# A change to a kernel

A Trainium2 kernel in raw Bass. Each change is traced through the code before it is run; then its result is given, and at the end why.

## The inputs

The reference program's inputs, by name, type and shape:

~~~text
x: float32 [32, 64, 256]
ctx_1024: float32 [32, 1601, 256]
L0_xattn_Wq: float32 [256, 256]
L0_xattn_bq: float32 [256]
L0_xattn_Wk: float32 [256, 256]
L0_xattn_bk: float32 [256]
L0_xattn_Wv: float32 [256, 256]
L0_xattn_bv: float32 [256]
L0_xattn_gamma: float32 [256]
L0_xattn_beta: float32 [256]
L0_attn_w_kv: float32 [256, 512]
L0_attn_w_q: float32 [128, 256]
L0_attn_b_q: float32 [128]
L0_attn_w_out: float32 [256, 256]
L0_attn_b_out: float32 [256]
L0_ffn_router_w: float32 [16, 256]
L0_ffn_router_bias: float32 [16]
L0_ffn_up_proj: float32 [16, 256, 128]
L0_ffn_gate_proj: float32 [16, 256, 128]
L0_ffn_down_proj: float32 [16, 128, 256]
L0_ffn_sh_gate: float32 [256, 256]
L0_ffn_sh_up: float32 [256, 256]
L0_ffn_sh_down: float32 [256, 256]
~~~

## The kernel

This version passes the check below. Parts that the changes do not touch are left out, as marked.

~~~python
from contextlib import ExitStack
import concourse.bass as bass
from concourse import mybir
def perceiver_layer(nc, t, out):
    fp32 = mybir.dt.float32
    i32 = mybir.dt.int32
    u32 = mybir.dt.uint32
    ALU = mybir.AluOpType
    ACT = mybir.ActivationFunctionType
    AX = mybir.AxisListType
    x_in, ctx_in = t["x"], t["ctx_1024"]
    NL, NB, D = x_in.shape
    KEYS = ctx_in.shape[1]
    P = 128
    DH = D // P
    TOK = NL * NB
    PAIRS = TOK // P
    KT = KEYS // P
    TAIL = KEYS - KT * P
    KB = -(-KEYS // 512)
    KW = [min(512, KEYS - 512 * kb) for kb in range(KB)]
    LN_EPS = 1e-5
    TG = 2 * (2 * (KB - 1) + 1)
    TGH = TG // 2
    PH = KB // 2
    PV_LATE = 6
    RING = 3
    QD = t["L0_attn_w_q"].shape[0]
    HEADS = 16
    HD = QD // HEADS
    DV = D // HEADS
    NP = NL // 2 + 1
    Q_SCALE = float(DV) ** -0.5
    NG = TOK // P
    GB = P // NL
    CHUNKS = (4, 5, 5, 2)
    ROWS = 4
    KV_RING = 4
    HG = 6
    GROUPS = [(h, min(HG, HEADS - h)) for h in range(0, HEADS, HG)]
    NE, _, HID = t["L0_ffn_up_proj"].shape
    TOPK = 2
    NK = NG * TOPK
    SLOTS = (TOPK * TOK + NE * (P - 1)) // P
    NOWHERE = TOPK * TOK
    ROW = D + 1
    cross = ExitStack()
    with cross:
        def sb(name, shape, dt=fp32):
            return cross.enter_context(nc.sbuf_tensor(name, shape, dt))
        def sem(name):
            return cross.enter_context(nc.semaphore(name))
        bank = [cross.enter_context(nc.psum_tensor(f"bank{n}", [P, 512], fp32)) for n in range(8)]
        mid = nc.dram_tensor("mid", [TOK, 2 * D], fp32).ap()
        rows_dram = nc.dram_tensor("rows_by_expert", [SLOTS * P, ROW], fp32).ap()
        y_dram = nc.dram_tensor("expert_out", [TOPK * TOK, D], fp32).ap()
# ... lines 57 to 118 left out
        UT = sb("UT", [P, DH, P])
# ... lines 120 to 181 left out
        S = bank[0:KB]
        T = bank[4:6]
        U = bank[6]
        M = bank[7]
# ... lines 186 to 290 left out
        before_done = sem("before_done")
        gap_ready = sem("gap_ready")
        gap_exp = sem("gap_exp")
        gap_sum_ready = sem("gap_sum_ready")
        mix_ready = sem("mix_ready")
        tiles_step = sem("tiles_step")
        first_ready = sem("first_ready")
        place_step = sem("place_step")
        place_ready = sem("place_ready")
        expert_step = sem("expert_step")
        dest_ready = sem("dest_ready")
        scattered = sem("scattered")
        shared_up_done = sem("shared_up_done")
        shared_silu = sem("shared_silu")
        shared_hid_ready = sem("shared_hid_ready")
        shared_done = sem("shared_done")
        shared_added = sem("shared_added")
        rowT_done = sem("rowT_done")
        rowT_copied = sem("rowT_copied")
        dest_copied = sem("dest_copied")
        gu_done = sem("gu_done")
        silu_done = sem("silu_done")
        hid_ready = sem("hid_ready")
        hidT_done = sem("hidT_done")
        hidT_copied = sem("hidT_copied")
        down_done = sem("down_done")
        y_ready = sem("y_ready")
        mixed_ready = sem("mixed_ready")
        out_ready = sem("out_ready")
        written = sem("written")
        kv_loaded = [sem(f"kv_loaded{r}") for r in range(KV_RING)]
        row_loaded = [sem(f"row_loaded{r}") for r in range(ROWS)]
        y_sent = [sem(f"y_sent{r}") for r in range(ROWS)]
        y_loaded = [sem(f"y_loaded{n}") for n in range(len(CHUNKS))]
        block = cross.enter_context(nc.Block())
        TGROUPS = [(kb, b, dh) for kb in range(KB - 1) for b in range(2) for dh in range(DH)] \
            + [(KB - 1, b, None) for b in range(2)]
        USES = [("T", n) for n in range(6)] + [("P", 0), ("T", 6), ("T", 7), ("P", 1)] \
            + [("T", n) for n in range(8, 12)] + [("P", 2), ("T", 12), ("T", 13), ("P", 3)]
        LATE_QUERIES = {1: (2, 0), 3: (2, 1), 5: (3, 0), 10: (3, 1)}
        def count_of(use, i):
            kind, n = USES[use]
            mine = sum(1 for m in range(use % 2, use + 1, 2) if USES[m][0] == kind)
            if kind == "T":
                return (t_dve if use % 2 else t_act), i * TGH + mine
            return (probT_dve if use % 2 else probT_act), (i - 1) * PH + mine
        def done_of(use, i):
            kind, n = USES[use]
            return (t_done, i * TG + (n + 1)) if kind == "T" else (probT_done, (i - 1) * KB + (n + 1))
        def copy_of(use):
            (kind, n), of = USES[use], T[use % 2]
            if kind == "P":
                rows, tiles = (P, 4) if n < KB - 1 else (TAIL, 1)
                return probT[0:rows, 4 * n:4 * n + tiles, :].rearrange("p a b -> p (a b)"), of[0:rows, 0:tiles * P]
            kb, b, dh = TGROUPS[n]
            if dh is None:
                return (ctxT[:, b, :, KT * P:KEYS],
                        of[:, 0:DH * P].rearrange("p (d k) -> p d k", d=DH)[:, :, 0:TAIL])
            return ctxT[:, b, dh, kb * 512:(kb + 1) * 512], of[:, :]
        @block.sync
        def _(sp):
            rows = x_in.rearrange("l b c -> (l b) c").rearrange("(i p) c -> p i c", p=P)
            for to, of in ((wq, "L0_xattn_Wq"), (wk, "L0_xattn_Wk")):
                sp.dma_start(to[:, :, :], t[of].rearrange("(k p) f -> p k f", p=P)).then_inc(qk_loaded, 16)
            for n in range(4):
                sp.dma_start(x_all[:, 4 * n:4 * n + 4, :], rows[:, 4 * n:4 * n + 4, :]).then_inc(x_loaded[n], 16)
            def load(i, r):
                pair = ctx_in[bass.ds(2 * i, 2)]
                sp.dma_start(ring[:, r, :, 0:KT, :].rearrange("p b k c -> p b (k c)"),
                             pair[:, 0:KT * P, :].rearrange("b (p k) c -> p b (k c)", k=KT)).then_inc(ctx_loaded[r], 16)
                sp.dma_start(ring[0:TAIL, r, :, KT, :],
                             pair[:, KT * P:KEYS, :].rearrange("b p c -> p b c")).then_inc(ctx_loaded[r], 16)
            def store(k):
                sp.wait_ge(n1_ready, k + 1)
                cols = mid.rearrange("(g q l) c -> l q g c", g=16, q=4)
                for b in range(2):
                    sp.dma_start(cols[bass.ds(2 * k + b, 1)].squeeze(0),
                                 stage[64 * b:64 * b + 64, :, :].rearrange("p a c -> p (a c)")).then_inc(stored, 16)
            sp.sem_inc(stored, 32)
# ... lines 370 to 394 left out
            def load_group(g, r):
                rows = mid[bass.ds(g * P, P)]
                sp.dma_start(kv_in[:, r, :], rows[:, D:2 * D]).then_inc(kv_loaded[r], 16)
                sp.dma_start(x1_all[:, bass.ds(g, 1), :].squeeze(1), rows[:, 0:D]).then_inc(kv_loaded[r], 16)
            def load_expert(e):
                for a, of in enumerate(("gate", "up")):
                    sp.dma_start(w_gu[:, bass.ds(e, 1), :, a * HID:(a + 1) * HID].squeeze(1),
                                 t[f"L0_ffn_{of}_proj"][bass.ds(e, 1)].squeeze(0).rearrange("(k p) h -> p k h", p=P))\
                        .then_inc(experts_loaded, 16)
                sp.dma_start(w_down[:, bass.ds(e, 1), :].squeeze(1), t["L0_ffn_down_proj"][bass.ds(e, 1)].squeeze(0))\
                    .then_inc(experts_loaded, 16)
            BLANKED = SLOTS // (NG - KV_RING)
            def blank_tiles(s, n):
                sp.dma_start(rows_dram[bass.ds(s * P, n * P)].rearrange("(s p) c -> p s c", p=P),
                             blank[:, :].unsqueeze(1).broadcast_to([P, n, ROW])).then_inc(blanked, 16)
# ... lines 410 to 422 left out
            def load_rows(s, r):
                sp.dma_start(row_in[:, r, :], rows_dram[bass.ds(s * P, P), :]).then_inc(row_loaded[r], 16)
# ... lines 425 to 453 left out
        def _(pool):
# ... lines 455 to 488 left out
            for n in range(4):
                part = slice(4 * n, 4 * n + 4)
                pool.wait_ge(x_mv_ready, 4 * n + 4)
                pool.tensor_scalar(x_var[:, part], x_mv[:, part, 1], LN_EPS, None, ALU.add).then_inc(x_var_ready, 1)
                pool.wait_ge(x_var_ready, n + 1)
                pool.tensor_tensor(x_rstd[:, part], x_var[:, part], m_half[:, part], ALU.pow).then_inc(x_rstd_ready, 1)
            def take_q(i, first=False):
                pool.wait_ge(qT_copied, 2 if first else 8)
                pool.tensor_copy(q_now[:, :, :], qT_all[:, :, bass.ds(i * P, P)]).then_inc(q_now_ready, 1)
            def deviation(k, n):
                pool.wait_ge(mv_ready, 2 * k + (n + 1))
                pool.tensor_tensor(var[:, n:n + 1], mv[:, n, 1:2], eps[:, :], ALU.add).then_inc(var_ready, 1)
                pool.wait_ge(var_ready, 2 * k + (n + 1))
                pool.tensor_tensor(rstd[:, n:n + 1], var[:, n:n + 1], m_half[:, 0:1], ALU.pow).then_inc(rstd_ready, 1)
# ... lines 503 to 524 left out
            def keys_by_head(g):
                pool.wait_ge(k2_copied, g + 1)
                pool.tensor_tensor(k_blk, k_T.unsqueeze(2).broadcast_to([P, GB, HEADS, NP]),
                                   k_mask[:, :].unsqueeze(1).unsqueeze(3).broadcast_to([P, GB, HEADS, NP]),
                                   ALU.mult).then_inc(k_blk_ready, 1)
            def deviation2(k):
                pool.wait_ge(mv2_ready, k + 1)
                pool.tensor_tensor(var[:, 0:1], mv[:, 0, 1:2], eps[:, :], ALU.add).then_inc(var2_ready, 1)
                pool.wait_ge(var2_ready, k + 1)
                pool.tensor_tensor(rstd[:, 0:1], var[:, 0:1], m_half[:, 0:1], ALU.pow).then_inc(rstd2_ready, 1)
            def copy_rows(k):
                pool.wait_ge(n2_ready, k + 1)
                pool.tensor_copy(n2_second[:, bass.ds(k, 1), 0:D].squeeze(1), n2_now).then_inc(n2b_ready, 1)
            def with_bias(g):
                pool.wait_ge(xnT2_done, g + 1)
                pool.tensor_tensor(x1_all[:, bass.ds(g, 1), :].squeeze(1), x1_all[:, bass.ds(g, 1), :].squeeze(1),
                                   bout_b[:, :], ALU.add).then_inc(x1b_ready, 1)
            def turn(i, ahead=True, back3=True, back4=True):
                if ahead:
                    with_bias(i)
                if back4:
                    copy_rows(i - 4)
                if ahead:
                    keys_by_head(i)
                if back3:
                    deviation2(i - 3)
            for k in range(TOPK):
                pool.iota(n2[k][:, :, D].bitcast(i32), pattern=[[P, NG]], base=k * TOK, channel_multiplier=1)\
                    .then_inc(dest_ready, 1)
            for i in range(4):
                turn(i, back3=i >= 3, back4=False)
            with pool.Fori(4, NG) as i:
                turn(i)
            for i in range(NG, NG + 4):
                turn(i, ahead=False, back3=i < NG + 3)
                if i == NG:
                    pool.wait_ge(x2_ready, NG - 3)
# ... lines 562 to 570 left out
            for g in range(NG):
                for k in range(TOPK):
                    c = g * TOPK + k
                    pool.indirect_dma_start(rows_dram, bass.IndirectOffsetOnAxis(ap=place_i[:, c:c + 1], axis=0),
                                            n2[k][:, g, :], None).then_inc(scattered, 16)
            def send(s, r):
                pool.wait_ge(y_ready, s + 1)
                pool.indirect_dma_start(y_dram, bass.IndirectOffsetOnAxis(ap=dest[:, s:s + 1], axis=0), y_sb[:, r, :], None,
                                        bounds_check=TOPK * TOK - 1, oob_is_err=False).then_inc(y_sent[r], 16)
            for n in range(SLOTS):
                send(n, n % ROWS)
        @block.scalar
        def _(act):
# ... lines 584 to 600 left out
            act.copy(bqk_col[:, :], bank[3][:, 300:300 + DH]).then_inc(wqk_copied, 1)
            act.copy(bk_row[:, :], bank[3][:, 0:D + 1]).then_inc(bk_row_copied, 1)
            act.wait_ge(wqk_copied, 2)
            def query_block(n, dc):
                act.wait_ge(qT_done, 2 * n + dc + 1)
                act.activation(qT_all[:, dc, 512 * n:512 * n + 512], bank[6 + dc][:, :], ACT.Identity,
                               bias=bqk_col[:, dc:dc + 1]).then_inc(qT_copied, 1)
            for n in range(4):
                for dh in range(DH):
                    act.wait_ge(xnT_done, n + 1)
                    act.copy(xnT[:, n % 2, dh, :], T[dh][:, :]).then_inc(xnT_copied, 1)
                if 1 <= n <= 2:
                    for dc in range(DH):
                        query_block(n - 1, dc)
            for m, to in enumerate((w_outT, sh_gateT, sh_upT, sh_downT)):
                act.wait_ge(prep_done, m + 1)
                act.copy(to[:, :, :].rearrange("p a b -> p (a b)"), bank[m][:, :]).then_inc(prep_copied, 1)
            def copy_out(i, use):
                act.wait_ge(*done_of(use, i))
                act.copy(*copy_of(use)).then_inc(count_of(use, i)[0], 1)
            def exps(i, kb):
                if kb == 0:
                    act.wait_ge(negmax_ready, i + 1)
                act.activation(prob[:, 512 * kb:512 * kb + KW[kb]], S[kb][:, 0:KW[kb]], ACT.Exp, bias=negmax[:, 0:1],
                               accum_out=sums[:, kb:kb + 1]).then_inc(exp_done, 1)
            def UT_evac(i):
                act.wait_ge(UT_done, i + 1)
                act.copy(UT[:, :, :].rearrange("p a b -> p (a b)"), M[:, 0:D]).then_inc(UT_copied, 1)
            def turn(i, ahead=True, back1=True, back2=True, also=None):
                for use in range(0, len(USES), 2):
                    if ahead if USES[use][0] == "T" else back1:
                        copy_out(i, use)
                    for after in (use, use + 1):
                        if also and after in also:
                            query_block(*also[after])
                    if back1 and 1 <= use // 2 <= KB:
                        exps(i - 1, use // 2 - 1)
                    if back2 and use == 10:
                        UT_evac(i - 2)
            turn(0, back1=False, back2=False, also=LATE_QUERIES)
            turn(1, back2=False)
            with act.Fori(2, PAIRS) as i:
                turn(i)
            turn(PAIRS, ahead=False)
            turn(PAIRS + 1, ahead=False, back1=False)
            def turn(i, p, ahead=True, back1=True, back2=True, back3=True, back4=True):
                if ahead:
                    act.wait_ge(xnT2_done, i + 1)
                    act.copy(x_nT.rearrange("p a b -> p (a b)"), bank[0][:, 0:D]).then_inc(xnT2_copied, 1)
                if back2:
                    act.wait_ge(attnT_done, i - 1)
                    act.copy(attnT[0:HG * NP].rearrange("p a b -> p (a b)"), bank[6][0:HG * NP, 0:len(GROUPS) * P])\
                        .then_inc(attnT_copied, 1)
                if ahead:
                    act.wait_ge(q2_done, i + 1)
                    act.activation(q_T[:, p, :], bank[0][:, D:D + P], ACT.Identity, bias=bq2_col[:, 0:1]).then_inc(q2_copied, 1)
                if back3:
                    act.wait_ge(oT_done, i - 2)
                    act.copy(oT.rearrange("p a b -> p (a b)"), bank[4][:, 0:D]).then_inc(oT_copied, 1)
                if back1:
                    act.wait_ge(shifted_ready, i)
                    act.activation(attn, attn, ACT.Exp).then_inc(exp2_done, 1)
                if ahead:
                    act.wait_ge(qN_done, i + 1)
                    act.copy(q_nat.rearrange("p (h d) -> p h d", h=HEADS),
                             bank[1][:, 0:QD].rearrange("p (d h) -> p h d", h=HEADS)).then_inc(qN_copied, 1)
                if back4:
                    act.wait_ge(n2T_done, i - 3)
                    for dh in range(DH):
                        act.copy(n2T[dh][:, bass.ds((i - 4) * P, P)], bank[6][:, dh * P:dh * P + P]).then_inc(n2T_copied, 1)
                    act.copy(n2_first[:, bass.ds(i - 4, 1), 0:D].squeeze(1), n2_now).then_inc(n2a_ready, 1)
            act.wait_ge(rest_loaded, 112)
            for i in range(4):
                turn(i, i % 2, True, i >= 1, i >= 2, i >= 3, False)
            with act.Fori(2, NG // 2) as it:
                for p in range(2):
                    turn(it * 2 + p, p)
            for i in range(NG, NG + 4):
                turn(i, i % 2, False, i < NG + 1, i < NG + 2, i < NG + 3)
                if i >= NG + 2:
# ... lines 681 to 691 left out
            def turn(s, p, ahead=True, back1=True):
                if ahead:
                    act.wait_ge(rowT_done, s + 1)
                    act.copy(rowT[:, p].rearrange("p a b -> p (a b)"), bank[p][:, 0:D]).then_inc(rowT_copied, 1)
                if back1:
                    act.wait_ge(gu_done, s)
                    act.activation(silu_g[:, 1 - p, :], bank[3 - p][:, 0:HID], ACT.Silu).then_inc(silu_done, 1)
            def hidden_out(k, p):
                act.wait_ge(hidT_done, k + 1)
                act.copy(hidT[:, p, :], bank[4 + p][:, 0:P]).then_inc(hidT_copied, 1)
# ... lines 702 to 711 left out
        def _(pe):
# ... lines 713 to 738 left out
            def queries_turned(n):
                pe.wait_ge(xn_ready, 4 * n + 4)
                if n >= 1:
                    pe.wait_ge(xnT_copied, 2 * n)
                for dh in range(DH):
                    for a in range(4):
                        last = pe.transpose(T[dh][:, a * P:a * P + P], xn_all[:, 4 * n + a, dh * P:dh * P + P], ident[:, :])
                last.then_inc(xnT_done, 1)
            def queries_projected(n, dc):
                pe.wait_ge(xnT_copied, 2 * n + 2)
                if n >= 1:
                    pe.wait_ge(qT_copied, 2 * n - 1 + dc)
                for k in range(DH):
                    last = pe.matmul(bank[6 + dc][:, :], wqk[:, k, dc * P:dc * P + P], xnT[:, n % 2, k, :],
                                     start=k == 0, stop=k == DH - 1)
                last.then_inc(qT_done, 1)
# ... lines 755 to 762 left out
            for m, of in enumerate((w_out, sh_gate, sh_up, sh_down)):
# ... lines 764 to 767 left out
                last.then_inc(prep_done, 1)
            def smalls_turned():
                pe.wait_ge(qT_copied, 8)
                for k in range(DH):
                    pe.transpose(M[:, k * QD:k * QD + QD], w_q[:, k * P:k * P + P], ident[:, :])
                    pe.transpose(M[:, 256 + k * NE:256 + k * NE + NE], router_w[:, k * P:k * P + P], ident[0:NE, 0:NE])
                pe.transpose(M[:, 300:300 + NP], w_kv4, ident[0:NP, 0:NP]).then_inc(prep_done, 1)
            def fill(i, r, use):
                (kind, n), to = USES[use], T[use % 2]
                if kind == "P":
                    pe.wait_ge(exp_done, (i - 1) * KB + (n + 1))
                    for a in range(4 if n < KB - 1 else 1):
                        k = 4 * n + a
                        rows = P if k < KT else TAIL
                        last = pe.transpose(to[0:rows, a * P:a * P + P], prob[:, k * P:k * P + rows], ident[:, :])
                    last.then_inc(probT_done, 1)
                    return
                kb, b, dh = TGROUPS[n]
                if dh is None:
                    for d in range(DH):
                        last = pe.transpose(to[:, d * P:d * P + TAIL], ring[0:TAIL, r, b, KT, d * P:d * P + P],
                                            ident[0:TAIL, 0:TAIL])
                else:
                    for a in range(4):
                        last = pe.transpose(to[:, a * P:a * P + P], ring[:, r, b, 4 * kb + a, dh * P:dh * P + P], ident[:, :])
                last.then_inc(t_done, 1)
            def scores(i, kb, dh):
                if dh == 0:
                    uses = [m for m, (kind, n) in enumerate(USES) if kind == "T" and TGROUPS[n][0] == kb]
                    for m in uses[-2:]:
                        pe.wait_ge(*count_of(m, i))
                    if kb == 0:
                        pe.wait_ge(q_now_ready, i + 1)
                for b in range(2):
                    last = pe.matmul(S[kb][64 * b:64 * b + 64, 0:KW[kb]], q_now[:, dh, 64 * b:64 * b + 64],
                                     ctxT[:, b, dh, 512 * kb:512 * kb + KW[kb]], start=dh == 0, stop=dh == DH - 1)
                if dh == DH - 1:
                    last.then_inc(scores_done, 1)
            def weigh(i, r, k):
                rows = P if k < KT else TAIL
                if k % 4 == 0:
                    pe.wait_ge(*count_of(USES.index(("P", k // 4)), i + 1))
                for b in range(2):
                    last = pe.matmul(U[64 * b:64 * b + 64, 0:D], probT[0:rows, k, 64 * b:64 * b + 64],
                                     ring[0:rows, r, b, k, :], start=k == 0, stop=k == KT)
                if k == KT:
                    last.then_inc(pv_done, 1)
            def flip(i):
                pe.wait_ge(Un_ready, i + 1)
                for dh in range(DH):
                    last = pe.transpose(M[:, dh * P:dh * P + P], Un[:, dh * P:dh * P + P], ident[:, :])
                last.then_inc(UT_done, 1)
            def project(i):
                pe.wait_ge(UT_copied, i + 1)
                for k in range(DH):
                    last = pe.matmul(M[:, D:2 * D], UT[:, k, :], wv[:, k, :], start=k == 0, stop=k == DH - 1)
                last.then_inc(res_done, 1)
            AFTER = {m: [("weigh2", PV_LATE + m)] for m in range(5)}
            AFTER[5] = [("weigh2", k) for k in range(PV_LATE + 5, KT + 1)]
            AFTER[7], AFTER[8] = [("scores", 0, 0)], [("scores", 0, 1)]
            AFTER[9] = [("flip",)]
            AFTER[10], AFTER[11] = [("weigh1", 0), ("weigh1", 1)], [("scores", 1, 0)]
            AFTER[12], AFTER[13] = [("scores", 1, 1), ("project",)], [("weigh1", 2)]
            AFTER[14], AFTER[15], AFTER[16] = [("weigh1", 3)], [("scores", 2, 0)], [("scores", 2, 1)]
            AFTER[17] = [("scores", 3, 0), ("scores", 3, 1)] + [("weigh1", k) for k in range(4, PV_LATE)]
            def turn(i, r, round_, ahead=True, back1=True, back2=True, before="all", also=None):
                def there(use, ahead, back1):
                    return ahead if USES[use][0] == "T" else back1
                was = {"all": (True, True), "first": (True, False), "last": (False, True), "none": (False, False)}[before]
                if ahead:
                    pe.wait_ge(ctx_loaded[r], round_ * 32 + 32)
                for use in range(len(USES)):
                    if there(use, ahead, back1):
                        earlier = [(m, i) for m in range(use - 2, -1, -2) if there(m, ahead, back1)] \
                            + [(m, i - 1) for m in range(len(USES) - 2 + use % 2, -1, -2) if there(m, *was)]
                        if earlier:
                            pe.wait_ge(*count_of(*earlier[0]))
                        fill(i, r, use)
                    if also and use in also:
                        queries_projected(*also[use])
                    for what, *args in AFTER.get(use, ()):
                        if what == "scores" and ahead:
                            scores(i, *args)
                        elif what == "weigh1" and back1:
                            if args[0] == 0 and back2:
                                pe.wait_ge(Un_ready, i - 1)
                            weigh(i - 1, (r - 1) % RING, *args)
                        elif what == "weigh2" and back2:
                            weigh(i - 2, (r - 2) % RING, *args)
                        elif what == "flip" and back2:
                            flip(i - 2)
                        elif what == "project" and back2:
                            project(i - 2)
            pe.wait_ge(xnT_copied, 8)
            pe.wait_ge(prep_copied, 4)
            turn(0, 0, 0, back1=False, back2=False, before="none", also=LATE_QUERIES)
            smalls_turned()
            pe.wait_ge(rest_loaded, 112)
            turn(1, 1, 0, back2=False, before="first")
            pe.wait_ge(smalls_ready, 2 * GB + 2)
            turn(2, 2, 0)
            with pe.Fori(0, (PAIRS - RING) // RING) as it:
                for u in range(RING):
                    turn(it * RING + (RING + u), u, it + 1)
            turn(PAIRS - 1, (PAIRS - 1) % RING, (PAIRS - 1) // RING)
            turn(PAIRS, PAIRS % RING, None, ahead=False)
            turn(PAIRS + 1, (PAIRS + 1) % RING, None, ahead=False, back1=False, before="last")
            def rows_in(i, r, round_):
                pe.wait_ge(kv_loaded[r], round_ * 32 + 32)
                for dh in range(DH):
                    last = pe.transpose(bank[0][:, dh * P:dh * P + P], kv_in[:, r, dh * P:dh * P + P], ident[:, :])
                last.then_inc(xnT2_done, 1)
            def values(i, r):
                by_head = kv_in[:, r, :].rearrange("p (v h) -> p h v", h=HEADS)
                for b in range(GB):
                    last = pe.matmul(bank[2 + b // 2][0:HG * NP, (b % 2) * D:(b % 2) * D + D],
                                     w_rep[:, b, :, :].rearrange("p h n -> p (h n)"), by_head, start=True, stop=True)
                last.then_inc(vrep_done, 1)
            def queries(i):
                pe.wait_ge(xnT2_copied, i + 1)
                for k in range(DH):
                    last = pe.matmul(bank[0][:, D:D + P], w_qT[:, k, :], x_nT[:, k, :], start=k == 0, stop=k == DH - 1)
                last.then_inc(q2_done, 1)
            def query_rows(i, p):
                pe.wait_ge(q2_copied, i + 1)
                pe.transpose(bank[1][:, 0:QD], q_T[:, p, :], ident[:, :]).then_inc(qN_done, 1)
            def keys(i):
                pe.wait_ge(qN_copied, i + 1)
                pe.matmul(bank[1][:, QD:QD + GB * NP], q_nat,
                          w_pick[:, :, :].rearrange("p b n -> p (b n)"), start=True, stop=True).then_inc(k2_done, 1)
            def group_scores(k, p):
                pe.wait_ge(k_blk_ready, k + 1)
                for b in range(GB):
                    last = pe.matmul(bank[5][NL * b:NL * b + NL, 0:HEADS * NP], q_T[:, p, NL * b:NL * b + NL],
                                     k_blk[:, b].rearrange("p h n -> p (h n)"), start=True, stop=True)
                last.then_inc(s2_done, 1)
            def attn_turned(k):
                pe.wait_ge(exp2_done, k + 1)
                flat = attn.rearrange("p h n -> p (h n)")
                for j, (h, n) in enumerate(GROUPS):
                    last = pe.transpose(bank[6][0:n * NP, j * P:j * P + P], flat[:, h * NP:(h + n) * NP], ident[:, :])
                last.then_inc(attnT_done, 1)
            def weighted(k, p):
                pe.wait_ge(attnT_copied, k + 1)
                pe.wait_ge(v_blk_ready, k * 2 + 2)
                for b in range(GB):
                    for j, (h, n) in enumerate(GROUPS):
                        last = pe.matmul(bank[7][NL * b:NL * b + NL, h * DV:(h + n) * DV], attnT[0:n * NP, j, NL * b:NL * b + NL],
                                         v_blk[p][0:n * NP, b, h:h + n, :].rearrange("p h v -> p (h v)"), start=True, stop=True)
                last.then_inc(pv2_done, 1)
            def out_turned(k):
                pe.wait_ge(o_copied, k + 1)
                for dh in range(DH):
                    last = pe.transpose(bank[4][:, dh * P:dh * P + P], o_sb[:, dh * P:dh * P + P], ident[:, :])
                last.then_inc(oT_done, 1)
            def out_product(k):
                pe.wait_ge(oT_copied, k + 1)
                for j in range(DH):
                    last = pe.matmul(bank[4][:, D:2 * D], oT[:, j, :], w_outT[:, j, :], start=j == 0, stop=j == DH - 1)
                last.then_inc(proj_done, 1)
            def normed_turned(k):
                pe.wait_ge(n2_ready, k + 1)
                for dh in range(DH):
                    last = pe.transpose(bank[6][:, dh * P:dh * P + P], n2_now[:, dh * P:dh * P + P], ident[:, :])
                last.then_inc(n2T_done, 1)
            def turn(i, r, round_, first=False, ahead=True, back1=True, back2=True, back3=True, back4=True, back5=True):
                p = r % 2
                if ahead:
                    if not first:
                        pe.wait_ge(q2_copied, i)
                    rows_in(i, r, round_)
                if back2:
                    if back5:
                        pe.wait_ge(n2T_copied, i * 2 - 8)
                    attn_turned(i - 2)
                if ahead:
                    if not first:
                        pe.wait_ge(v_blk_ready, i * 2)
                    values(i, r)
                    queries(i)
                if back1:
                    if back2:
                        pe.wait_ge(shifted_ready, i - 1)
                    group_scores(i - 1, 1 - p)
                if back3:
                    if back4:
                        pe.wait_ge(x2_ready, i - 3)
                    out_turned(i - 3)
                if back2:
                    if back3:
                        pe.wait_ge(o_copied, i - 2)
                    weighted(i - 2, p)
                if ahead:
                    if not first:
                        pe.wait_ge(k2_copied, i)
                    query_rows(i, p)
                if back4:
                    if back5:
                        pe.wait_ge(n2T_copied, i * 2 - 8)
                    normed_turned(i - 4)
                if back3:
                    out_product(i - 3)
                if ahead:
                    keys(i)
# ... lines 972 to 980 left out
            def router(blocks):
                for k in range(DH):
                    for n in blocks:
                        last = pe.matmul(bank[0][NL * n:NL * n + NL, :], router_T[:, k, :], n2T[k][:, 512 * n:512 * n + 512],
                                         start=k == 0, stop=k == DH - 1)
                last.then_inc(logitsT_done, 1)
            def router_turned(blocks, n):
                pe.wait_ge(logitsT_copied, n)
                lo, hi = NL * blocks[0], NL * blocks[-1] + NL
                for a in range(4):
                    last = pe.transpose(bank[7][:, a * P + lo:a * P + hi], logitsT[lo:hi, a * P:a * P + P], ident[lo:hi, lo:hi])
                last.then_inc(logits_done, 1)
            def shared_half(q, a, hc):
                if q >= 1:
                    pe.wait_ge(shared_hid_ready if a else shared_silu, DH * (q - 1) + hc + 1)
                w = sh_upT if a else sh_gateT
                for k in range(DH):
                    last = pe.matmul(bank[1 + DH * a + hc][:, :], w[:, k, hc * P:hc * P + P],
                                     n2T[k][:, 512 * q:512 * q + 512], start=k == 0, stop=k == DH - 1)
                last.then_inc(shared_up_done, 1)
            for i in range(NG, NG + 4):
                turn(i, i % KV_RING, None, False, False, i < NG + 1, i < NG + 2, i < NG + 3)
                if i == NG + 1:
                    router((0, 1, 2))
# ... lines 1005 to 1015 left out
            def shared_up(q):
                for a in range(2):
                    for hc in range(DH):
                        shared_half(q, a, hc)
            def shared_down(q):
                pe.wait_ge(shared_hid_ready, DH * q + DH)
                for a in range(4):
                    m = 4 * q + a
                    if m >= 2:
                        pe.wait_ge(shared_added, m - 1)
                    for hc in range(DH):
                        last = pe.matmul(bank[5 + m % 2][:, 0:D], sh_hid[:, q % 2, hc, a * P:a * P + P], sh_downT[:, hc, :],
                                         start=hc == 0, stop=hc == DH - 1)
                    last.then_inc(shared_done, 1)
# ... lines 1030 to 1041 left out
            def load_experts(round_):
                pe.load(expert_now, experts_i[0:1, bass.ds(round_ * ROWS, ROWS)])
            def next_experts(round_):
                for old, now in zip(expert_old, expert_now[2:]):
                    pe.reg_mov(old, now)
                load_experts(round_)
                up = [pe.snap(reg, min_val=0, max_val=NE - 1) for reg in expert_now]
                return up, [pe.snap(reg, min_val=0, max_val=NE - 1) for reg in expert_old] + up[0:2]
            def expert_of(s):
                return pe.value_load(experts_i[0:1, s + 1:s + 2], min_val=0, max_val=NE - 1)
            def rows_T(s, r, round_):
                pe.wait_ge(row_loaded[r], round_ * 16 + 16)
                for dh in range(DH):
                    last = pe.transpose(bank[r % 2][:, dh * P:dh * P + P], row_in[:, r, dh * P:dh * P + P], ident[:, :])
                last.then_inc(rowT_done, 1)
            def gate_up(s, p, e):
                pe.wait_ge(rowT_copied, s + 1)
                for k in range(DH):
                    last = pe.matmul(bank[2 + p][:, 0:2 * HID], rowT[:, p, k, :], w_gu[:, bass.ds(e, 1), k, :].squeeze(1),
                                     start=k == 0, stop=k == DH - 1)
                last.then_inc(gu_done, 1)
            def hidden_T(s, p):
                pe.wait_ge(hid_ready, s + 1)
                pe.transpose(bank[4 + p][:, 0:P], hid[:, p, :], ident[:, :]).then_inc(hidT_done, 1)
            def back(s, p, e, first=False):
                pe.wait_ge(hidT_copied, s + 1)
                if not first:
                    pe.wait_ge(y_ready, s - 1)
                pe.matmul(bank[6 + p][:, 0:D], hidT[:, p, :], w_down[:, bass.ds(e, 1), :].squeeze(1), start=True, stop=True)\
                    .then_inc(down_done, 1)
            def turn(s, r, round_, ahead=True, back1=True, back2=True, back3=True, back5=True, experts=None):
                p = r % 2
                if ahead:
                    rows_T(s, r, round_)
                if back1:
                    gate_up(s - 1, 1 - p, experts[0][r] if experts else expert_of(s - 1))
                if back3:
                    back(s - 3, 1 - p, experts[1][r] if experts else expert_of(s - 3), first=not back5)
                if back2:
                    hidden_T(s - 2, p)
            pe.wait_ge(expert_step, 4)
# ... lines 1083 to 1098 left out
        def _(dve):
            def x_statistics(n):
                dve.wait_ge(x_loaded[n], 16)
                for a in range(4 * n, 4 * n + 4):
                    dve.bn_stats(x_stats[:, a, :], x_all[:, a, :]).then_inc(x_stat_ready, 1)
                for a in range(4 * n, 4 * n + 4):
                    dve.wait_ge(x_stat_ready, a + 1)
                    dve.bn_aggr(x_mv[:, a, :], x_stats[:, a, :]).then_inc(x_mv_ready, 1)
            def x_normed(n):
                dve.wait_ge(x_rstd_ready, n + 1)
                for a in range(4 * n, 4 * n + 4):
                    dve.tensor_scalar(xn_all[:, a, :], x_all[:, a, :], x_mv[:, a, 0:1], x_rstd[:, a:a + 1],
                                      ALU.subtract, ALU.mult).then_inc(xn_ready, 1)
            def small_operands():
                dve.wait_ge(prep_done, 5)
                dve.wait_ge(zeroed, 6)
                for b in range(GB):
                    mine = slice(NL * b, NL * b + NL)
                    dve.tensor_copy(w_pick[mine, b, :], M[mine, 300:300 + NP]).then_inc(smalls_ready, 1)
                    dve.tensor_copy(w_rep[mine, b, :, :], M[mine, 300:300 + NP].unsqueeze(1).broadcast_to([NL, HG, NP]))\
                        .then_inc(smalls_ready, 1)
                dve.tensor_copy(w_qT[:, :, :].rearrange("p a b -> p (a b)"), M[:, 0:DH * QD]).then_inc(smalls_ready, 1)
                dve.tensor_copy(router_T[:, :, 0:NE], M[:, 256:256 + DH * NE].rearrange("p (k e) -> p k e", k=DH))\
                    .then_inc(smalls_ready, 1)
# ... lines 1123 to 1130 left out
            def copy_out(i, use):
                dve.wait_ge(*done_of(use, i))
                dve.tensor_copy(*copy_of(use)).then_inc(count_of(use, i)[0], 1)
            def block_max(i, kb):
                dve.wait_ge(scores_done, i * KB + (kb + 1))
                dve.tensor_reduce(blockmax[:, kb:kb + 1], S[kb][:, 0:KW[kb]], AX.X, ALU.max).then_inc(blockmax_ready, 1)
            def row_max(i):
                dve.wait_ge(blockmax_ready, i * KB + KB)
                dve.tensor_reduce(rowmax[:, :], blockmax[:, :], AX.X, ALU.max).then_inc(rowmax_ready, 1)
                dve.wait_ge(rowmax_ready, i + 1)
                dve.tensor_tensor(topped[:, :], rowmax[:, :], shift[:, bass.ds(i, 1)], ALU.add).then_inc(topped_ready, 1)
                dve.wait_ge(topped_ready, i + 1)
                dve.tensor_tensor(negmax[:, :], shift[:, bass.ds(i, 1)], topped[:, :], ALU.subtract).then_inc(negmax_ready, 1)
            def row_sum(k):
                dve.wait_ge(exp_done, k * KB + KB)
                dve.tensor_reduce(rowsum[:, :], sums[:, :], AX.X, ALU.add).then_inc(rowsum_ready, 1)
                dve.wait_ge(rowsum_ready, k + 1)
                dve.reciprocal(rinv[:, :], rowsum[:, :]).then_inc(rinv_ready, 1)
            def normalise(k):
                dve.wait_ge(pv_done, k + 1)
                dve.wait_ge(rinv_ready, k + 1)
                dve.tensor_scalar(Un[:, :], U[:, 0:D], rinv[:, 0:1], None, ALU.mult).then_inc(Un_ready, 1)
            def residual(k):
                dve.wait_ge(res_done, k + 1)
                dve.tensor_tensor(res[:, :], M[:, D:2 * D], xn_all[:, bass.ds(k, 1), :].squeeze(1), ALU.add).then_inc(res_ready, 1)
                dve.wait_ge(res_ready, k + 1)
                dve.bn_stats(stats[:, 0, :], res[:, :]).then_inc(stat_ready, 1)
                dve.wait_ge(stat_ready, 2 * k + 1)
                dve.tensor_copy(seen[:, :], stats[:, 0, 0:1])
                dve.bn_aggr(mv[:, 0, :], stats[:, 0, :]).then_inc(mv_ready, 1)
                dve.wait_ge(mv_ready, 2 * k + 1)
                dve.scalar_tensor_tensor(scaled[:, :], res[:, :], mv[:, 0, 0:1], gamma_b[:, :],
                                         ALU.subtract, ALU.mult).then_inc(scaled_ready, 1)
            def first_norm(k):
                dve.wait_ge(scaled_ready, k + 1)
                dve.wait_ge(rstd_ready, 2 * k + 1)
                dve.wait_ge(stored, k * 32 + 32)
                dve.scalar_tensor_tensor(stage[:, 0, :], scaled[:, :], rstd[:, 0:1], x_all[:, bass.ds(k, 1), :].squeeze(1),
                                         ALU.mult, ALU.add).then_inc(x1_ready, 1)
                dve.wait_ge(x1_ready, k + 1)
                dve.bn_stats(stats[:, 1, :], stage[:, 0, :]).then_inc(stat_ready, 1)
                dve.wait_ge(stat_ready, 2 * k + 2)
                dve.tensor_copy(seen[:, :], stats[:, 1, 0:1])
                dve.bn_aggr(mv[:, 1, :], stats[:, 1, :]).then_inc(mv_ready, 1)
            def second_norm(k):
                dve.wait_ge(rstd_ready, 2 * k + 2)
                dve.tensor_scalar(stage[:, 1, :], stage[:, 0, :], mv[:, 1, 0:1], rstd[:, 1:2],
                                  ALU.subtract, ALU.mult).then_inc(n1_ready, 1)
            def turn(i, ahead=True, back1=True, back2=True, back3=True):
                for use in range(1, len(USES), 2):
                    if ahead if USES[use][0] == "T" else back1:
                        copy_out(i, use)
                    if use == 3 and back3:
                        first_norm(i - 3)
                    if use == 5 and back2:
                        normalise(i - 2)
                    if use == 9:
                        if back1:
                            row_sum(i - 1)
                        if ahead:
                            block_max(i, 0)
                        if back3:
                            second_norm(i - 3)
                    if use == 13:
                        if ahead:
                            block_max(i, 1)
                        if back2:
                            residual(i - 2)
                if ahead:
                    block_max(i, 2)
                    block_max(i, 3)
                    row_max(i)
            for a in range(PAIRS):
                if a >= 1:
                    dve.wait_ge(dot_ready, a)
                dve.tensor_tensor_reduce(out=dotted[:, :], in0=xn_all[:, a, :], in1=bk_row[:, 0:D], scale=1.0,
                                         scalar=bk_row[:, D:D + 1], op0=ALU.mult, op1=ALU.add,
                                         accum_out=shift[:, a:a + 1]).then_inc(dot_ready, 1)
            dve.wait_ge(dot_ready, PAIRS)
            dve.sem_inc(shift_ready, PAIRS)
            turn(0, back1=False, back2=False, back3=False)
            small_operands()
            turn(1, back2=False, back3=False)
            dve.wait_ge(rest_loaded, 112)
            dve.wait_ge(xnb_ready, 2)
            turn(2, back3=False)
            with dve.Fori(3, PAIRS) as i:
                turn(i)
            turn(PAIRS, ahead=False)
            turn(PAIRS + 1, ahead=False, back1=False)
            turn(PAIRS + 2, ahead=False, back1=False, back2=False)
            scores_ = bank[5][:, 0:HEADS * NP].rearrange("p (h n) -> p h n", h=HEADS)
            wide = [P, HEADS, NP]
            def shifted(k):
                dve.wait_ge(s2_done, k + 1)
                dve.tensor_reduce(head_max[:, :], scores_, AX.X, ALU.max).then_inc(head_max_ready, 1)
                dve.wait_ge(head_max_ready, k + 1)
                dve.tensor_tensor(attn, scores_, head_max[:, :].unsqueeze(2).broadcast_to(wide), ALU.subtract)\
                    .then_inc(shifted_ready, 1)
            def normed(k, first=False):
                dve.wait_ge(rstd2_ready, k + 1)
                if not first:
                    dve.wait_ge(n2T_done, k)
                    dve.wait_ge(n2a_ready, k)
                    dve.wait_ge(n2b_ready, k)
                dve.tensor_scalar(n2_now, x2_all[:, bass.ds(k, 1), :].squeeze(1),
                                  mv[:, 0, 0:1], rstd[:, 0:1], ALU.subtract, ALU.mult).then_inc(n2_ready, 1)
            def head_sums(k):
                dve.wait_ge(exp2_done, k + 1)
                dve.tensor_reduce(head_sum[:, :], attn, AX.X, ALU.add).then_inc(head_sum_ready, 1)
            def head_inverse(k):
                dve.wait_ge(head_sum_ready, k + 1)
                dve.wait_ge(o_copied, k)
                dve.reciprocal(head_inv[:, :], head_sum[:, :]).then_inc(head_inv_ready, 1)
            def divided(k):
                dve.wait_ge(pv2_done, k + 1)
                dve.wait_ge(head_inv_ready, k + 1)
                dve.tensor_tensor(o_sb.rearrange("p (v h) -> p h v", h=HEADS), bank[7][:, 0:D].rearrange("p (h v) -> p h v", v=DV),
                                  head_inv[:, :].unsqueeze(2).broadcast_to([P, HEADS, DV]), ALU.mult).then_inc(o_copied, 1)
            def values_by_head(i, p):
                rows = HG * NP
                dve.wait_ge(vrep_done, i + 1)
                for a in range(2):
                    dve.tensor_tensor(v_blk[p][0:rows, 2 * a:2 * a + 2],
                                      bank[2 + a][0:rows, :].rearrange("p (b h v) -> p b h v", b=2, h=HEADS),
                                      v_mask[0:rows, :].unsqueeze(1).unsqueeze(3).broadcast_to([rows, 2, HEADS, DV]),
                                      ALU.mult).then_inc(v_blk_ready, 1)
            def keys_out(i):
                dve.wait_ge(k2_done, i + 1)
                dve.tensor_copy(k_T, bank[1][:, QD:QD + GB * NP].rearrange("p (b n) -> p b n", b=GB)).then_inc(k2_copied, 1)
            def summed(k):
# ... lines 1262 to 1270 left out
                dve.bn_aggr(mv[:, 0, :], stats[:, 0, :]).then_inc(mv2_ready, 1)
            def turn(i, p, ahead=True, back1=True, back2=True, back3=True, back4=True):
                if back4:
                    normed(i - 4, first=back4 == "first")
                if back1:
                    shifted(i - 1)
                if ahead:
                    if back2:
                        dve.wait_ge(pv2_done, i - 1)
                    values_by_head(i, p)
                    if back1:
                        dve.wait_ge(k_blk_ready, i)
                    keys_out(i)
                if back1:
                    head_sums(i - 1)
                if back2:
                    divided(i - 2)
                if back1:
                    if back2:
                        head_inverse(i - 1)
                    else:
                        dve.wait_ge(head_sum_ready, i)
                        dve.reciprocal(head_inv[:, :], head_sum[:, :]).then_inc(head_inv_ready, 1)
                if back3:
                    summed(i - 3)
            dve.wait_ge(masks_ready, 11)
# ... lines 1297 to 1303 left out
            def top_values(n, first, size):
                dve.wait_ge(logits_done, n)
                by_block = [P, size, GB, NE]
                last = slice(first, first + size)
                dve.tensor_tensor(logits.rearrange("p (n a) e -> p n a e", n=4)[:, last],
                                  bank[7][:, :].rearrange("p (a n e) -> p n a e", a=4, e=NL)[:, last, :, 0:NE],
                                  rbias_b[:, :].unsqueeze(1).unsqueeze(1).broadcast_to(by_block), ALU.add).then_inc(logits_ready, 1)
                dve.wait_ge(logits_ready, n)
                for g in range(4 * first, 4 * (first + size)):
                    dve.max(best[:, g, :], logits[:, g, :]).then_inc(best_ready, 1)
            def top_places(first, size):
                for g in range(4 * first, 4 * (first + size)):
                    dve.wait_ge(best_ready, g + 1)
                    dve.max_index(best_at[:, g, :], best[:, g, :], logits[:, g, :]).then_inc(best_at_ready, 1)
# ... lines 1318 to 1322 left out
            def shared_hidden(q):
                for hc in range(DH):
                    dve.wait_ge(shared_silu, DH * q + hc + 1)
                    dve.wait_ge(shared_up_done, 2 * DH * q + DH + hc + 1)
                    if q >= 2:
                        dve.wait_ge(shared_done, 4 * (q - 1))
                    dve.tensor_tensor(sh_hid[:, q % 2, hc, :], bank[1 + DH + hc][:, :], sh_silu[:, hc, :], ALU.mult)\
                        .then_inc(shared_hid_ready, 1)
            def shared_add(q):
                for m in range(4 * q, 4 * q + 4):
                    dve.wait_ge(shared_done, m + 1)
                    dve.tensor_tensor(x2_all[:, m, :], x2_all[:, m, :], bank[5 + m % 2][:, 0:D], ALU.add).then_inc(shared_added, 1)
# ... lines 1335 to 1348 left out
            dve.wait_ge(before_done, 1)
            dve.tensor_scalar(tiles_i[:, :], bank[0][:, 0:NE], float(P - 1), None, ALU.add).then_inc(tiles_step, 1)
            dve.wait_ge(tiles_step, 1)
            dve.tensor_single_scalar(tiles_h[:, :], tiles_i[:, :], P.bit_length() - 1, ALU.logical_shift_right).then_inc(tiles_step, 1)
# ... lines 1353 to 1375 left out
            dve.wait_ge(expert_step, 2)
            dve.tensor_scalar(expert_m[:, :], expert_f[:, :], float(NE - 1), None, ALU.min).then_inc(expert_step, 1)
            dve.wait_ge(expert_step, 3)
            dve.tensor_copy(experts_i[:, 1:SLOTS + 2], expert_m[:, :]).then_inc(expert_step, 1)
# ... lines 1380 to 1383 left out
            dve.wait_ge(gap_exp, 1)
            dve.tensor_scalar(gap_s[:, :], gap_e[:, :], 1.0, None, ALU.add).then_inc(gap_sum_ready, 1)
            dve.wait_ge(gap_sum_ready, 1)
            dve.reciprocal(mix[:, 0, :], gap_s[:, :]).then_inc(mix_ready, 1)
            dve.wait_ge(mix_ready, 1)
            dve.tensor_tensor(mix[:, 1, :], gap_e[:, :], mix[:, 0, :], ALU.mult).then_inc(mix_ready, 1)
            def dest_of(s, r, round_):
                dve.wait_ge(row_loaded[r], round_ * 16 + 16)
                dve.tensor_copy(dest[:, bass.ds(s, 1)], row_in[:, r, D:ROW].bitcast(u32)).then_inc(dest_copied, 1)
            def hidden(s, p):
                dve.wait_ge(silu_done, s + 1)
                dve.tensor_tensor(hid[:, p, :], bank[2 + p][:, HID:2 * HID], silu_g[:, p, :], ALU.mult).then_inc(hid_ready, 1)
            def result(s, r, round_, first=False):
                if not first:
                    dve.wait_ge(y_sent[r], round_ * 16)
                dve.wait_ge(down_done, s + 1)
                dve.tensor_copy(y_sb[:, r, :], bank[6 + r % 2][:, 0:D]).then_inc(y_ready, 1)
            def turn(s, r, round_, first=False):
                dest_of(s, r, round_)
                hidden(s - 1, (r - 1) % 2)
                result(s - 3, (r - 3) % ROWS, round_ - (1 if r < 3 else 0), first)
# ... lines 1405 to 1432 left out
_INS = ["x", "ctx_1024", "L0_xattn_Wq", "L0_xattn_bq", "L0_xattn_Wk", "L0_xattn_bk", "L0_xattn_Wv", "L0_xattn_bv",
# ... lines 1434 to 1436 left out
def kernel(**inputs):
# ... lines 1438 to 1443 left out
    for name in _INS:
        a = _np.ascontiguousarray(inputs[name])
        arrays[f"in_{name}_dram"] = a
        tensors[name] = nc.dram_tensor(f"in_{name}_dram", a.shape, _mybir.dt.from_np(a.dtype), kind="ExternalInput").ap()
    shape = inputs["x"].shape
    out = nc.dram_tensor("out_dram", shape, _mybir.dt.from_np(_np.dtype("float32")), kind="ExternalOutput").ap()
# ... lines 1450 to 1453 left out
~~~

## The check

Each version is built for the chip and then run in the instruction-level simulator with its race detector on. The run must end, and the outputs must be finite and agree with the reference within bounds. A version can fail by a data race, a semaphore race, a deadlock, NaN or inf, wrong values, a read of memory that it has not written, or a refusal by the build. The simulator fills memory that was never written with NaN and refuses most reads of bytes that still belong to an earlier tile.

## Change 1, to the kernel above

~~~diff
--- before.py
+++ after.py
@@ -327,7 +327,7 @@
             + [(KB - 1, b, None) for b in range(2)]
         USES = [("T", n) for n in range(6)] + [("P", 0), ("T", 6), ("T", 7), ("P", 1)] \
             + [("T", n) for n in range(8, 12)] + [("P", 2), ("T", 12), ("T", 13), ("P", 3)]
-        LATE_QUERIES = {1: (2, 0), 3: (2, 1), 5: (3, 0), 10: (3, 1)}
+        LATE_QUERIES = ({3: (2, 0), 11: (2, 1)}, {1: (3, 0), 3: (3, 1)})
         def count_of(use, i):
             kind, n = USES[use]
             mine = sum(1 for m in range(use % 2, use + 1, 2) if USES[m][0] == kind)
@@ -637,8 +637,8 @@
                         exps(i - 1, use // 2 - 1)
                     if back2 and use == 10:
                         UT_evac(i - 2)
-            turn(0, back1=False, back2=False, also=LATE_QUERIES)
-            turn(1, back2=False)
+            turn(0, back1=False, back2=False, also=LATE_QUERIES[0])
+            turn(1, back2=False, also=LATE_QUERIES[1])
             with act.Fori(2, PAIRS) as i:
                 turn(i)
             turn(PAIRS, ahead=False)
@@ -833,6 +833,7 @@
             def turn(i, r, round_, ahead=True, back1=True, back2=True, before="all", also=None):
                 def there(use, ahead, back1):
                     return ahead if USES[use][0] == "T" else back1
+                smalls_after = None
                 was = {"all": (True, True), "first": (True, False), "last": (False, True), "none": (False, False)}[before]
                 if ahead:
                     pe.wait_ge(ctx_loaded[r], round_ * 32 + 32)
@@ -845,6 +846,10 @@
                         fill(i, r, use)
                     if also and use in also:
                         queries_projected(*also[use])
+                        if also[use] == (3, 1):
+                            smalls_after = use + 4
+                    if smalls_after == use:
+                        smalls_turned()
                     for what, *args in AFTER.get(use, ()):
                         if what == "scores" and ahead:
                             scores(i, *args)
@@ -860,10 +865,9 @@
                             project(i - 2)
             pe.wait_ge(xnT_copied, 8)
             pe.wait_ge(prep_copied, 4)
-            turn(0, 0, 0, back1=False, back2=False, before="none", also=LATE_QUERIES)
-            smalls_turned()
+            turn(0, 0, 0, back1=False, back2=False, before="none", also=LATE_QUERIES[0])
             pe.wait_ge(rest_loaded, 112)
-            turn(1, 1, 0, back2=False, before="first")
+            turn(1, 1, 0, back2=False, before="first", also=LATE_QUERIES[1])
             pe.wait_ge(smalls_ready, 2 * GB + 2)
             turn(2, 2, 0)
             with pe.Fori(0, (PAIRS - RING) // RING) as it:
~~~

### Trace

1. The diff, hunk by hunk.
 - Hunk 1 (`LATE_QUERIES`): one dict becomes two. Turn 0 gets {3: (2,0), 11: (2,1)}; turn 1 gets {1: (3,0), 3: (3,1)}. Touches `bank[6]`, `bank[7]`, `xnT`, `qT_all`, `qT_done`, `qT_copied`.
 - Hunk 2 (ScalarE): `turn(0)` and `turn(1)` take the two dicts.
 - Hunks 3 and 4 (TensorE `turn`): `smalls_after` is set to `use + 4` after block (3,1), and `smalls_turned()` runs at that use. Touches `M` (`bank[7]`) and `prep_done`.
 - Hunk 5 (TensorE): the `smalls_turned()` call between turns 0 and 1 is removed, and `also=LATE_QUERIES[1]` is given to turn 1.
 - No hunk touches the sync, Pool or VectorE streams.

2. Query blocks, hunk 1. `queries_projected(n, dc)` waits `qT_copied` at 2n-1+dc: 3 for (2,0), 4 for (2,1), 5 for (3,0), 6 for (3,1). ScalarE copies in the order (0,0), (0,1), (1,0), (1,1), (2,0), (2,1), (3,0), (3,1), making counts 1 to 8. Block (3,0) rewrites `bank[6]` after count 5, which is the copy of (2,0); block (3,1) rewrites `bank[7]` after count 6, the copy of (2,1). The write-after-read on both banks is closed. The operand `xnT[:, n % 2, ...]` is complete, since TensorE waits `xnT_copied` 8 before turn 0.

3. ScalarE side, hunk 2. Its loop visits even uses and serves `after in (use, use + 1)`. Turn 0: use 2 serves key 3, use 10 serves key 11. Turn 1: use 0 serves key 1, use 2 serves key 3. The `qT_done` values awaited are 2n+dc+1 = 5, 6, 7, 8, matching TensorE's emission order. The pairing itself holds.

4. Does `bank[6]` (`U`) meet `weigh` too early in turn 1? `AFTER[10]` issues `weigh1` 0 on `U` with back1 true and back2 false, so no `Un_ready` wait applies. Block (3,0) must be copied out first. `smalls_turned()` starts with `pe.wait_ge(qT_copied, 8)` and stands at use 3 + 4 = 7, ahead of use 10 on the same queue. That would close the access, provided that TensorE gets there.

5. Can Pool's `take_q` starve? For later turns it waits `qT_copied` 8, and TensorE needs `q_now_ready` 2 only at `scores(1, 0, 0)` in `AFTER[7]`. Blocks (3,0) and (3,1) are emitted at uses 1 and 3, before that. The order is consistent so long as use 3 is reached. That leaves the moved call and who depends on it.

6. Consumers of `smalls_turned`, hunks 3 to 5. Its last transpose increments `prep_done`. The four loop items over `(w_out, sh_gate, sh_up, sh_down)` give 1 to 4, and ScalarE waits m+1 up to 4 for them, so the smalls are number 5. On VectorE, `small_operands()` opens with `dve.wait_ge(prep_done, 5)` and reads `M[mine, 300:300 + NP]`, which is what `smalls_turned` writes. The VectorE stream is
 `turn(0, back1=False, back2=False, back3=False)`, `small_operands()`, `turn(1, back2=False, back3=False)`.
 So every VectorE copy of turn 1 comes after the wait for `prep_done` 5. The question is whether TensorE can get through uses 0 to 7 of turn 1 without one of those copies.

7. Constants. The 18 entries of `USES` hold 14 T and 4 P, with KB = 4 and TG = 2*(2*3+1) = 14, TGH = 7. Odd T uses are 1, 3, 5, 7, 11, 13, 15: seven copies on `t_dve` per turn. After turn 0, `t_dve` is 7.

8. TensorE in turn 1 (`before="first"`, so `was` = (True, False)).
 - Use 0: the earlier same-parity T use of turn 0 is 16, copied by ScalarE. Passes, and the fill goes to `T[0]`.
 - Use 1: searching the odd uses of turn 0 downward skips 17 (P) and finds 15. `count_of(15, 0)` gives (`t_dve`, 7). Passes. Fill of `T[1]`, then `queries_projected(3, 0)`, which needs `qT_copied` 5 and gets it.
 - Use 2: waits ScalarE's copy of use 0 in turn 1. ScalarE makes it after TensorE's fill. Passes.
 - Use 3: `earlier[0]` is (1, 1). `count_of(1, 1)` gives `t_dve`, 1*7 + 1 = 8.
 The eighth increment is VectorE's `copy_out(1, 1)`, the first action of its `turn(1)`.

9. Following the wait. VectorE has run `turn(0)` and stands in `small_operands()` at `prep_done` >= 5 with the value at 4. The fifth increment is in `smalls_turned()`, after use 7 of turn 1, and TensorE stands at use 3 in front of the fill. TensorE waits `t_dve` 8 from VectorE; VectorE waits `prep_done` 5 from TensorE. Matmuls and transposes on this queue complete in program order, as the Trainium skill's TensorE page states, and a semaphore wait on VectorE holds its in-order queue, so neither side can reach its release by another path. Use 3's `queries_projected(3, 1)` also lies behind the fill, so `qT_copied` stays at 7.

10. Could VectorE be stopped earlier, so that something differs? Its turn 0 needs the odd T fills of turn 0 and `scores_done` 1 to 4; TensorE emits all of these before turn 1, with no new dependency on the smalls. `q_now_ready` 1 comes from `take_q` with `first=True`, needing only `qT_copied` 2. Turn 0 therefore completes and both engines reach their blocked points. Before the change, `smalls_turned()` preceded turn 1 and its wait for `qT_copied` 8 was met by blocks all issued by the end of turn 0, so no cycle existed there.

11. Could an unseen increment lift `prep_done` to 5? Lines 755 to 762 and 764 to 767 are partly left out. An additional increment would let ScalarE's waits at m+1 pass before the bank they guard is written, and would let `small_operands` read `M` unready, so the printed numbering leaves room for exactly four before the smalls. The left-out lines 1123 to 1130 follow the wait in VectorE's program and do not move it. The `zeroed` producer is not shown, and is not needed for the finding.

12. Other hazards. Turn 1's `flip` and `project`, which also write `M`, are off because back2 is False. The smalls' write to `M` would follow `qT_copied` 8. No race occurs on the part that executes.

13. Weighing. The cycle between TensorE at use 3 of turn 1 and VectorE at `prep_done` 5 depends on no timing and is met on every schedule. Nothing earlier in the changed order reads bad data or breaks an operand rule. The forecast is a hang: the simulator should stop with TensorE waiting for `t_dve` 8 and VectorE for `prep_done` 5.

Verdict before the run: it deadlocks (chance of passing: 3 in 100).

### Result

The version deadlocked.

~~~text
DeadlockException: Deadlock detected!
simulate(): machine quiescent with 26 timeline(s) still parked — deadlock:
  core 0 I-1134: parked on SemWait { wait: SyncWait { sync_type: semaphore, id: 126, ant_name: Some("qT_done"), wait_mode: sem_ge_imm, wait_value: Some(8), wait_reg: None }, receive_overhead_ns: 8 }
  core 0 I-1675: parked on SemWait { wait: SyncWait { sync_type: semaphore, id: 132, ant_name: Some("t_dve"), wait_mode: sem_ge_imm, wait_value: Some(8), wait_reg: None }, receive_overhead_ns: 29 }
[cut]
~~~

## Trying a fix

Step 9 found it. I-1675's `t_dve` 8 is TensorE's wait before the use-3 fill; I-1134's `qT_done` 8 is ScalarE's wait for block (3,1) behind that fill. VectorE's `prep_done` 5 is cut from the message. `small_operands()` must follow `turn(1)`.

~~~diff
--- before.py
+++ after.py
@@ -1214,6 +1214,6 @@
             dve.sem_inc(shift_ready, PAIRS)
             turn(0, back1=False, back2=False, back3=False)
+            turn(1, back2=False, back3=False)
             small_operands()
-            turn(1, back2=False, back3=False)
             dve.wait_ge(rest_loaded, 112)
             dve.wait_ge(xnb_ready, 2)
~~~

VectorE's turn 1 now supplies `t_dve` 8, so TensorE reaches block (3,1) and the smalls. No printed step of turn 1 needs `smalls_ready`; TensorE awaits it only before turn 2, whose `flip` is the next write to `M`, so the later reads stay guarded. `qT_copied` 8 still precedes the smalls and `weigh`. The remaining risk is a left-out Pool wait on `smalls_ready`, which is unlikely. Chance of passing: 91 in 100.

The patched version passed the check.

The run confirms that the reorder ends the wait cycle with outputs within bounds; the patched version was not run on a chip. The patch cures the fault. The cause's "must follow `turn(1)`" is too strong: the call could also stand inside turn 1, from just after `copy_out(1, 5)` on, since TensorE's use-7 fill needs that copy.

## Why change 1 failed

The deciding rule comes from the code: each engine's releasing increment lies behind its own wait in program order, so no timing frees either. Before the change, `smalls_turned()` stood ahead of turn 1 and needed no VectorE copy of that turn. The Trainium skill's page on debugging hangs counts unsatisfiable waits among the causes, so a chip would hang too (not run).

The trace in hindsight. The forecast was right. Step 9 decided it, on the order found in step 6 and the count in step 8. Step 11 inferred from the wait constants that the left-out lines add no increment of `prep_done` to the four before the smalls. The deadlock, and the patched version's pass with `small_operands()` alone moved, fit that inference. Step 11 is wrong that the left-out lines 1123 to 1130 follow the wait in VectorE's program. The calls of `x_statistics` and `x_normed` must stand there, since the printed loop before `turn(0)` already reads `xn_all`, so those calls run before `small_operands()`. The finding does not rest on them.

To carry over. When a block that signals another engine moves later in its engine's program, find where the consumer waits for that signal and check that no increment the producer awaits before the new position lies behind that wait, directly or through a third engine.
